# A change to a kernel

A Trainium2 kernel in raw Bass. Each change is traced through the code before it is run; then its result is given, and at the end why.

## The inputs

From the reference program:

~~~python
kernel_name = 'mk_sandwich_d1_jaxref_r4_19d24e'
~~~

The reference program's inputs, by name, type and shape:

~~~text
L0_attn_u: float32 [8, 512, 256]
L0_attn_in_proj_w: float32 [1024, 256]
L0_attn_out_proj_w: float32 [256, 512]
L0_attn_fwd_conv_w: float32 [512, 1, 4]
L0_attn_fwd_conv_b: float32 [512]
L0_attn_fwd_x_proj_w: float32 [96, 512]
L0_attn_fwd_dt_w: float32 [512, 64]
L0_attn_fwd_dt_b: float32 [512]
L0_attn_fwd_A_log: float32 [512, 16]
L0_attn_fwd_D: float32 [512]
L0_attn_bwd_conv_w: float32 [512, 1, 4]
L0_attn_bwd_conv_b: float32 [512]
L0_attn_bwd_x_proj_w: float32 [96, 512]
L0_attn_bwd_dt_w: float32 [512, 64]
L0_attn_bwd_dt_b: float32 [512]
L0_attn_bwd_A_log: float32 [512, 16]
L0_attn_bwd_D: float32 [512]
L0_ffn_w_gate: int32 [768, 256]
L0_ffn_w_up: int32 [768, 256]
L0_ffn_w_down: int32 [256, 768]
~~~

## The kernel

This version passes the check below. Parts that the changes do not touch are left out, as marked.

~~~python
from contextlib import ExitStack
import concourse.bass as bass
from concourse import mybir
F32 = mybir.dt.float32
I32 = mybir.dt.int32
ALU = mybir.AluOpType
ACT = mybir.ActivationFunctionType
P = 128
BATCH, L, D_MODEL = 8, 512, 256
D_INNER, N_STATE, DT_RANK, D_CONV = 512, 16, 64, 4
HIDDEN = 768
J = D_INNER // P
K_MODEL = D_MODEL // P
T = L // P
H = HIDDEN // P
PROJ = DT_RANK + 2 * N_STATE
BIAS_ROW = PROJ
PAD = D_CONV - 1
STEPS = 2 * N_STATE
SLOTS = STEPS * J
RING = 4
LN_EPS = 1e-5
# ... lines 23 to 83 stand in the diff
        self.number, self.i, self.step = number, i, step
        self.parity = number % 2
    def __add__(self, n):
        return Row(self.number + n, self.i, self.step)
    def count(self, per, more):
        fixed = per * self.number + more
        if self.i is None:
            return fixed if fixed > 0 else None
        return self.i * (per * self.step) + fixed
    def last(self):
# ... lines 94 to 135 stand in the diff
def walk(eng, engine, unit, piece, drain):
    mine = parts(engine)
    def iteration(row, tail, following):
        for slot in range(SLOTS):
            unit(row, slot)
            for _, name, arg, whose, part in (x for x in mine if x[0] == slot):
                if (whose != TAIL or tail) and (whose != NEXT or following):
                    piece(row + whose, name, arg, part)
        drain(row)
    for _, name, arg, whose, part in mine:
        if whose == NEXT:
            piece(Row(0), name, arg, part)
    iteration(Row(0), False, True)
    with eng.Fori(0, (BATCH - 2) // 2) as i:
        iteration(Row(1, i, 2), True, True)
        iteration(Row(2, i, 2), True, True)
    iteration(Row(BATCH - 1), True, False)
    for _, name, arg, whose, part in mine:
# ... lines 154 to 160 stand in the diff
            return ctx.enter_context(nc.sbuf_tensor(name, shape, dt))
        def sem(name):
            return ctx.enter_context(nc.semaphore(name))
        decay = ctx.enter_context(nc.psum_tensor("decay", [P, RING, L], F32))
        h_t = ctx.enter_context(nc.psum_tensor("h_t", [P, 2, D_INNER], F32))
        banks = ctx.enter_context(nc.psum_tensor("banks", [P, 2, 512], F32))
        w_in = sb("w_in", [P, K_MODEL, 2 * D_INNER])
        w_conv = sb("w_conv", [P, 2, J, D_CONV])
        b_conv = sb("b_conv", [P, 2, J])
        conv_diag = sb("conv_diag", [P, 2, J, D_CONV, P])
        w_skip = sb("w_skip", [P, 2, J])
        skip_diag = sb("skip_diag", [P, 2, J, P])
        w_xproj = sb("w_xproj", [P, 2, J, PROJ])
        w_dt = sb("w_dt", [PROJ + 1, 2, D_INNER])
        a_neg = sb("a_neg", [P, 2, J, N_STATE])
        w_out = sb("w_out", [P, J, D_MODEL])
        w_gate = sb("w_gate", [P, K_MODEL, HIDDEN])
        w_up = sb("w_up", [P, K_MODEL, HIDDEN])
        w_down = sb("w_down", [P, H, D_MODEL])
# ... lines 180 to 185 left out
        normed_t = sb("normed_t", [P, K_MODEL, L])
        stats = sb("stats", [P, T, 6])
# ... lines 188 to 190 left out
        x_in = sb("x_in", [P, 2, L + 2 * PAD])
        xc = sb("xc", [P, 2, J, L])
        proj = sb("proj", [PROJ + 1, 2, L])
        c_nat = sb("c_nat", [P, 2, 2, T, N_STATE])
        sp_e = sb("sp_e", [P, L])
        sp_log = sb("sp_log", [P, L])
        sp_w = sb("sp_w", [P, L])
        sp_relu = sb("sp_relu", [P, L])
        dt = sb("dt", [P, 2, J, L])
        dtx = sb("dtx", [P, 2, J, L])
        b_wide = sb("b_wide", [P, RING, L])
        drive = sb("drive", [P, RING, L])
# ... lines 203 to 205 left out
        hidden = sb("hidden", [P, H, L])
        gated_t = hidden[:, 0:J, :]
        gate_i32 = acc[:, :, :, :].rearrange("p a t d -> p (a t d)")[:, 0:K_MODEL * HIDDEN].bitcast(I32)
        up_i32 = acc[:, :, :, :].rearrange("p a t d -> p (a t d)")[:, K_MODEL * HIDDEN:2 * K_MODEL * HIDDEN].bitcast(I32)
        down_i32 = hidden[:, :, :].rearrange("p a b -> p (a b)")[:, 0:H * D_MODEL].bitcast(I32)
        b_rows = nc.dram_tensor("b_rows", (2, 2, N_STATE, L), F32, kind="Internal").ap()
        w_in_loaded, w_conv_loaded, w_rest_loaded, w_int_loaded = map(sem, ("w_in_loaded", "w_conv_loaded", "w_rest_loaded", "w_int_loaded"))
        ident_zeroed, ident_made, consts_made = map(sem, ("ident_zeroed", "ident_made", "consts_made"))
        rows_made, diag_made = map(sem, ("rows_made", "diag_made"))
        a_min, a_exp, a_made, int_cast = map(sem, ("a_min", "a_exp", "a_made", "int_cast"))
        x_loaded, x1_loaded, out_stored = map(sem, ("x_loaded", "x1_loaded", "out_stored"))
        decay_made, drive_made, scan_made = map(sem, ("decay_made", "drive_made", "scan_made"))
        reset_made = sem("reset_made")
        h_t_made, acc_made = map(sem, ("h_t_made", "acc_made"))
        b_wide_loaded = [sem(f"b_wide_loaded{k}") for k in range(RING)]
        b_stored = [sem(f"b_stored{r}") for r in range(2)]
# ... lines 222 to 228 stand in the diff
        BANK = lambda f: banks[:, f.bank, :]
        def emptied(eng, row, *needs, free=None):
            for k in range(2):
                uses = [f for f in (Fill(row, name, arg) for name, arg in needs) if f.bank == k]
# ... lines 233 to 239 stand in the diff
            def load_x(row):
                number = row.index()
                wait(sp, ln["in"]["normed"], row.count(1, 0))
                sp.dma_start(x[:, :, :], a["u"][bass.ds(number, 1)].rearrange("b (t p) d -> p (b t) d", p=P)).then_inc(x_loaded, 16)
            def load_x1(row):
                number = row.index()
                wait(sp, out_stored, row.count(32, 0))
                sp.dma_start(x1[:, :, :], a["u"][bass.ds(number, 1)].rearrange("b (t p) d -> p (b t) d", p=P)).then_inc(x1_loaded, 16)
            def load_b(row, step):
                r, n = divmod(step, N_STATE)
                if n == 0 and row.i is None:
                    sp.wait_ge(b_stored[r], row.count(16, 16))
                wait(sp, drive_made, row.count(SLOTS, J * (step - RING + 1)))
                sp.dma_start(b_wide[:, step % RING, :], b_rows[row.parity, r, n:n + 1, :].partition_broadcast(P)
                             ).then_inc(b_wide_loaded[step % RING], 16)
            sp.dma_start(x[:, :, :], a["u"][0:1].rearrange("b (t p) d -> p (b t) d", p=P)).then_inc(x_loaded, 16)
            sp.dma_start(w_in[:, :, :], a["in_proj_w"].rearrange("(k p) n -> p k n", p=P)).then_inc(w_in_loaded, 16)
            for r, d in enumerate(("fwd", "bwd")):
                sp.dma_start(w_xproj[:, r, :, :], a[f"{d}_x_proj_w"].rearrange("(j p) n -> p j n", p=P)).then_inc(w_rest_loaded, 16)
                sp.dma_start(w_dt[0:DT_RANK, r, :], a[f"{d}_dt_w"]).then_inc(w_rest_loaded, 16)
                sp.dma_start(w_dt[BIAS_ROW:BIAS_ROW + 1, r, :], a[f"{d}_dt_b"].rearrange("(o n) -> o n", o=1)).then_inc(w_rest_loaded, 16)
            sp.dma_start(w_out[:, :, :], a["out_proj_w"].rearrange("(j p) n -> p j n", p=P)).then_inc(w_rest_loaded, 16)
# ... lines 262 to 269 left out
            def piece(row, name, arg, part):
                if name == "x_proj":
                    emptied(sp, row, ("x_proj", arg))
                    for k in range(RING):
                        wait(sp, b_wide_loaded[k], row.count(16 * STEPS // RING, -16 * STEPS // RING))
                    sp.dma_start(b_rows[row.parity, arg], proj[DT_RANK:DT_RANK + N_STATE, arg, :]).then_inc(b_stored[arg], 16)
                if name == "gate":
                    load_x1(row)
                if name == "z" and arg == 0 and not row.last():
                    load_x(row + 1)
                if name == "down_proj":
                    number = row.index()
                    sp.wait_ge(ln["ffn"]["added"], row.count(2, arg + 1))
                    sp.dma_start(out[bass.ds(number, 1), arg * 2 * P:(arg + 1) * 2 * P, :].rearrange("b (t p) d -> p (b t) d", p=P),
                                 x1[:, 2 * arg:2 * arg + 2, :]).then_inc(out_stored, 16)
            walk(sp, "sp", unit, piece, lambda row: None)
            sp.wait_ge(out_stored, 32 * BATCH)
        @block.gpsimd
        def _(pool):
            pool.memset(ident[:, :], 0.0).then_inc(ident_zeroed, 1)
            pool.wait_ge(ident_zeroed, 1)
            pool.affine_select(out=ident[:, :], in_=ident[:, :], compare_op=ALU.not_equal, fill=1.0, base=0,
                               pattern=[[-1, P]], channel_multiplier=1).then_inc(ident_made, 1)
            pool.memset(eps[:, :], LN_EPS)
# ... lines 294 to 299 stand in the diff
                    for k in range(2):
                        pool.wait_ge(b_stored[k], (row + 1).count(16, 16))
# ... lines 302 to 315 stand in the diff
                wait(pool, drive_made, row.count(SLOTS, -SLOTS + SLOTS // 2 * (r + 1) - J + arg + 1))
                pool.wait_ge(dt_made, made)
                pool.tensor_tensor(dtx[:, r, arg, :], dt[:, r, arg, :], xc[:, r, arg, :], ALU.mult).then_inc(dtx_made, 1)
            walk(pool, "pool", unit, piece, lambda row: None)
        @block.scalar
        def _(act):
            for r, d in enumerate(("fwd", "bwd")):
                act.dma_start(w_conv[:, r, :, :], a[f"{d}_conv_w"]).then_inc(w_conv_loaded, 16)
                act.dma_start(b_conv[:, r, :], a[f"{d}_conv_b"]).then_inc(w_conv_loaded, 16)
                act.dma_start(w_skip[:, r, :], a[f"{d}_D"]).then_inc(w_conv_loaded, 16)
                act.dma_start(a_neg[:, r, :, :], a[f"{d}_A_log"].rearrange("(j p) n -> p j n", p=P)).then_inc(w_conv_loaded, 16)
            act.dma_start(gate_i32.rearrange("p (k n) -> p k n", k=K_MODEL), a["w_gate"].rearrange("(k p) n -> p k n", p=P)).then_inc(w_int_loaded, 16)
            act.dma_start(up_i32.rearrange("p (k n) -> p k n", k=K_MODEL), a["w_up"].rearrange("(k p) n -> p k n", p=P)).then_inc(w_int_loaded, 16)
            act.dma_start(down_i32.rearrange("p (i n) -> p i n", i=H), a["w_down"].rearrange("(i p) n -> p i n", p=P)).then_inc(w_int_loaded, 16)
# ... lines 330 to 334 left out
            def use_table(which):
                if which == "exp" and table[0] != "exp":
                    act.preload_act_table_set("natural_log_exp_and_others")
                table[0] = which
            def unit(row, slot):
                use_table("exp")
                step, j = divmod(slot, J)
                r, n = divmod(step, N_STATE)
                if n == 0:
# ... lines 344 to 350 stand in the diff
            def read_bank(row, name, arg):
                f = Fill(row, name, arg)
                act.wait_ge(bank_filled, f.filled())
                return f, bank_emptied[f.bank]
            def rstd_of(kind, count, tiles):
                use_table("exp")
                act.wait_ge(ln[kind]["mean"], count)
                act.activation(log_vars[kind][:, tiles], mean_vars[kind][:, tiles, 1], ACT.Ln, bias=eps[:, 0:1]).then_inc(ln[kind]["log"], 1)
                act.wait_ge(ln[kind]["log"], count)
                act.activation(rstds[kind][:, tiles], log_vars[kind][:, tiles], ACT.Exp, scale=-0.5).then_inc(ln[kind]["rstd"], 1)
            def piece(row, name, arg, part):
                if name in ("norm_in", "norm_x1"):
                    rstd_of(name[5:], row.count(1, 1), slice(0, T))
                elif name in ("out_proj", "down_proj"):
                    rstd_of("attn" if name == "out_proj" else "ffn", row.count(2, arg + 1), slice(2 * arg, 2 * arg + 2))
                elif name in ("x_t", "x1_t"):
                    f, done = read_bank(row, name, arg)
                    act.activation(normed_t[:, arg, :], BANK(f), ACT.Copy).then_inc(done, 1)
                elif name == "in_proj":
                    f, done = read_bank(row, name, arg)
                    act.activation(x_in[:, arg % 2, PAD:PAD + L], BANK(f), ACT.Copy).then_inc(done, 1)
                elif name in ("conv_fwd", "conv_bwd"):
                    r = int(name == "conv_bwd")
                    use_table("silu")
                    wait(act, dtx_made, row.count(2 * J, -J + J * r))
                    f, done = read_bank(row, name, arg)
                    act.activation(xc[:, r, arg, :], BANK(f), ACT.Silu, bias=b_conv[:, r, arg:arg + 1]).then_inc(done, 1)
                elif name == "x_proj":
                    wait(act, b_stored[arg], row.count(16, 0))
                    f, done = read_bank(row, name, arg)
                    act.activation(proj[0:PROJ, arg, :], banks[0:PROJ, f.bank, :], ACT.Copy).then_inc(done, 1)
                elif name == "c_t":
                    wait(act, acc_made, row.count(SLOTS, -SLOTS))
                    f, done = read_bank(row, name, arg)
# ... lines 385 to 387 left out
                elif name == "d_term":
                    if row.i is None and row.number == 0:
                        act.wait_ge(int_cast, 1)
                    f, done = read_bank(row, name, arg)
                    act.activation(acc[:, row.parity, arg, :], BANK(f), ACT.Copy).then_inc(done, 1)
                elif name in ("dt_fwd", "dt_bwd"):
                    r = int(name == "dt_bwd")
                    made = row.count(2 * J, J * r + arg + 1)
                    use_table("exp")
                    wait(act, dt_made, row.count(2 * J, J * r + arg))
                    f, done = read_bank(row, name, arg)
                    act.activation(sp_relu[:, :], BANK(f), ACT.Relu)
                    act.activation(sp_e[:, :], BANK(f), ACT.Abs).then_inc(done, 1)
                    act.wait_ge(done, f.emptied())
                    act.activation(sp_e[:, :], sp_e[:, :], ACT.Exp, scale=-1.0).then_inc(exp_made, 1)
                    act.wait_ge(exp_made, made)
                    act.activation(sp_w[:, :], sp_e[:, :], ACT.Copy, bias=1.0).then_inc(one_plus_made, 1)
                    act.activation(sp_log[:, :], sp_e[:, :], ACT.Ln, bias=1.0).then_inc(log_made, 1)
                elif name == "z":
                    wait(act, gated, row.count(T, 0))
                    use_table("silu")
                    f, done = read_bank(row, name, arg)
                    act.activation(z[:, arg, :], BANK(f), ACT.Silu).then_inc(done, 1)
                elif name == "gated_t":
                    f, done = read_bank(row, name, arg)
                    act.activation(gated_t[:, arg, :], BANK(f), ACT.Copy).then_inc(done, 1)
                elif name == "gate_proj":
                    use_table("silu")
                    f, done = read_bank(row, name, arg)
                    act.activation(hidden[:, arg, :], BANK(f), ACT.Silu, scale=SCALE).then_inc(done, 1)
# ... lines 418 to 427 stand in the diff
                wait(pe, acc_made, row.count(SLOTS, number + 1 - 2))
                for j in range(J):
                    last = pe.transpose(h_t[:, number % 2, j * P:(j + 1) * P], h[:, step % 2, j, t * P:(t + 1) * P], ident[:, :])
                last.then_inc(h_t_made, 1)
            def unit(row, slot):
                step, j = divmod(slot, J)
                if step:
                    transpose_step(row, step - 1, j)
            def drain(row):
                for t in range(T):
                    transpose_step(row, STEPS - 1, t)
            pe.wait_ge(ident_made, 1)
# ... lines 440 to 514 stand in the diff
            dve.memset(proj[BIAS_ROW:BIAS_ROW + 1, :, :], 1.0)
            dve.memset(w_dt[DT_RANK:PROJ, :, :], 0.0).then_inc(rows_made, 1)
            dve.wait_ge(w_conv_loaded, 16 * 8)
            dve.tensor_scalar(a_neg[:, :, :, :], a_neg[:, :, :, :], A_LOG_MAX, None, ALU.min).then_inc(a_min, 1)
            def weights():
                dve.wait_ge(ident_made, 1)
                for j in range(J):
                    for r in range(2):
                        for tap in range(D_CONV):
                            dve.tensor_scalar(conv_diag[:, r, j, tap, :], ident[:, :], w_conv[:, r, j, tap:tap + 1], None, ALU.mult)
                        last = dve.tensor_scalar(skip_diag[:, r, j, :], ident[:, :], w_skip[:, r, j:j + 1], None, ALU.mult)
                last.then_inc(diag_made, 1)
                dve.wait_ge(a_exp, 1)
                dve.tensor_scalar(a_neg[:, :, :, :], a_neg[:, :, :, :], -1.0, None, ALU.mult).then_inc(a_made, 1)
                dve.wait_ge(w_int_loaded, 16 * 3)
                flat = lambda w: w[:, :, :].rearrange("p a b -> p (a b)")
                dve.tensor_copy(flat(w_gate), gate_i32)
                dve.tensor_copy(flat(w_up), up_i32)
                dve.tensor_copy(flat(w_down), down_i32).then_inc(int_cast, 1)
            def scan(row, slot):
# ... lines 535 to 550 stand in the diff
                if n == 0:
                    emptied(dve, row, ("c_t", r), *([("d_term", t)] if step == 0 else []))
                dve.wait_ge(h_t_made, row.count(SLOTS, number + 1))
                if step:
                    dve.wait_ge(acc_made, row.count(SLOTS, number + 1 - T))
                dve.scalar_tensor_tensor(out=acc[:, row.parity, t, :], in0=h_t[:, number % 2, :], scalar=c_nat[:, row.parity, r, t, n:n + 1],
# ... lines 557 to 563 stand in the diff
                for t in range(T):
                    accumulate(row, STEPS - 1, t)
            def moments(kind, count, src, tiles):
                for k, t in enumerate(tiles):
                    last = dve.bn_stats(stats[:, t, :], src(k))
                last.then_inc(ln[kind]["stats"], 1)
                dve.wait_ge(ln[kind]["stats"], count)
                dve.memset(marker[:, :], 0.0)
                for t in tiles:
                    last = dve.bn_aggr(mean_vars[kind][:, t, :], stats[:, t, :])
                last.then_inc(ln[kind]["mean"], 1)
            def normalise(kind, count, src, tiles):
                dve.wait_ge(ln[kind]["rstd"], count)
                for k, t in enumerate(tiles):
                    last = dve.tensor_scalar(normed[:, t, :], src(k), mean_vars[kind][:, t, 0:1], rstds[kind][:, t:t + 1], ALU.subtract, ALU.mult)
                return last
            def piece(row, name, arg, part):
                if name == "norm_in":
                    if part == "stats":
                        dve.wait_ge(x_loaded, row.count(16, 16))
                        moments("in", row.count(1, 1), lambda t: x[:, t, :], range(T))
                        return
                    wait(dve, ln["ffn"]["added"], row.count(2, -2))
                    normalise("in", row.count(1, 1), lambda t: x[:, t, :], range(T)).then_inc(ln["in"]["normed"], 1)
                    if row.i is None and row.number == 0:
                        weights()
                elif name == "d_term":
                    pass
                elif name in ("dt_fwd", "dt_bwd"):
# ... lines 593 to 601 stand in the diff
                    for t in range(T):
                        dve.tensor_tensor(acc[:, row.parity, t, :], acc[:, row.parity, t, :], z[:, t, :], ALU.mult).then_inc(gated, 1)
                elif name in ("out_proj", "down_proj"):
                    kind = "attn" if name == "out_proj" else "ffn"
                    count = row.count(2, arg + 1)
                    tiles = range(2 * arg, 2 * arg + 2)
                    f = Fill(row, name, arg)
                    rows = lambda k: banks[:, f.bank, k * D_MODEL:(k + 1) * D_MODEL]
                    if part == "stats":
                        dve.wait_ge(bank_filled, f.filled())
                        moments(kind, count, rows, tiles)
                        return
                    normalise(kind, count, rows, tiles).then_inc(bank_emptied[f.bank], 1)
                    dve.wait_ge(bank_emptied[f.bank], f.emptied())
                    if name == "out_proj":
                        dve.wait_ge(x1_loaded, row.count(16, 16))
                    dve.tensor_tensor(x1[:, 2 * arg:2 * arg + 2, :], x1[:, 2 * arg:2 * arg + 2, :], normed[:, 2 * arg:2 * arg + 2, :], ALU.add
                                      ).then_inc(ln[kind]["added"], 1)
                elif name == "norm_x1":
                    if part == "stats":
                        dve.wait_ge(ln["attn"]["added"], row.count(2, 2))
                        moments("x1", row.count(1, 1), lambda t: x1[:, t, :], range(T))
                        return
                    normalise("x1", row.count(1, 1), lambda t: x1[:, t, :], range(T)).then_inc(ln["x1"]["normed"], 1)
                elif name == "up_proj":
                    f = Fill(row, name, arg)
                    dve.wait_ge(bank_filled, f.filled())
                    emptied(dve, row, ("gate_proj", arg))
                    dve.scalar_tensor_tensor(out=hidden[:, arg, :], in0=BANK(f), scalar=SCALE * SCALE, in1=hidden[:, arg, :],
                                             op0=ALU.mult, op1=ALU.mult).then_inc(bank_emptied[f.bank], 1)
# ... lines 632 to 662 left out
~~~

## The check

Each version is built for the chip and then run in the instruction-level simulator with its race detector on. The run must end, and the outputs must be finite and agree with the reference within bounds. A version can fail by a data race, a semaphore race, a deadlock, NaN or inf, wrong values, a read of memory that it has not written, or a refusal by the build. The simulator fills memory that was never written with NaN and refuses most reads of bytes that still belong to an earlier tile. The race detector takes semaphore waits and drains, with what follows from them, as order. Queue order serves between TensorE's matmuls and transposes, except in the row-tile case below; on another engine it does not order a compute instruction's write after an earlier compute instruction's read, whatever the distance. It also counts as data races, when nothing orders them, two engines on one PSUM bank and 32-partition quadrant, reads included; two matmuls from different row tiles of one tiling mode into one bank and quadrant; and two Pool instructions in which different Q7 cores both read or both write the same 16 partitions, the cores being counted from each operand's start partition. A wait on an engine's compute instruction covers its earlier compute instructions. Most reads of SBUF or PSUM bytes last written under another tensor's name are refused, padding included.

## Change 1, to the kernel above

~~~diff
--- before.py
+++ after.py
@@ -23,61 +23,90 @@
 SCALE = 1.0 / 127.0
 A_LOG_MAX = 84.0
 TAIL, HERE, NEXT = -1, 0, 1
+WORK = {"dt_bwd": (1, 1), "dt_fwd": (1, 1), "gated_t": (.5, 1), "out_proj": (4, 2), "z": (2, 1), "x1_t": (.5, 1),
+        "gate_proj": (2, 1), "up_proj": (2, 1), "down_proj": (6, 3), "x_t": (.5, 1), "in_proj": (2, 1),
+        "conv_fwd": (4, 2), "conv_bwd": (4, 2), "x_proj": (4, 2), "c_t": (.5, 1), "d_term": (2, 1)}
+ORDER = (
+    [("gate", 0, TAIL, 0), ("dt_bwd", 0, HERE, 1), ("gated_t", 0, TAIL, 4)] + [("gated_t", k, TAIL, 0) for k in range(1, J)]
+    + [("dt_bwd", 1, HERE, 0), ("out_proj", 0, TAIL, 0), ("dt_bwd", 2, HERE, 0), ("out_proj", 1, TAIL, 0), ("norm_x1", 0, TAIL, 0)]
+    + [("z", t, HERE, 0) for t in range(T)]
+    + [("x1_t", k, TAIL, 0) for k in range(K_MODEL)] + [("dt_bwd", 3, HERE, 0)]
+    + [(name, i + k, TAIL, 0) for i in range(0, H, 2) for name in ("gate_proj", "up_proj") for k in range(2)]
+    + [("down_proj", 0, TAIL, 0), ("down_proj", 1, TAIL, 0), ("norm_in", 0, NEXT, 0)]
+    + [("x_t", k, NEXT, 0) for k in range(K_MODEL)]
+    + [("in_proj", 0, NEXT, 0), ("in_proj", 1, NEXT, 0), ("conv_fwd", 0, NEXT, 0), ("conv_bwd", 0, NEXT, 0),
+       ("in_proj", 2, NEXT, 0), ("conv_fwd", 1, NEXT, 0), ("conv_bwd", 1, NEXT, 0), ("in_proj", 3, NEXT, 0),
+       ("conv_fwd", 2, NEXT, 0), ("conv_bwd", 2, NEXT, 0), ("conv_fwd", 3, NEXT, 0), ("conv_bwd", 3, NEXT, 0)]
+    + [("x_proj", r, NEXT, 0) for r in range(2)] + [("c_t", r, NEXT, 0) for r in range(2)]
+    + [(name, k, NEXT, 0) for k in range(J) for name in ("dt_fwd", "d_term")])
+SLOT_WORK = 1.06
+DT_GAP = 4
+NORM_GAP = {"norm_x1": (4, 4), "norm_in": (2, 5)}
+LAGS = {
+    "sp": {"": (4, {"gate": 0, "z": 0, "down_proj": 6})},
+    "act": {"": (4, {"norm_in": 4, "norm_x1": 4, "out_proj": 6, "down_proj": 6})},
+    "dve": {"stats": (2, {"norm_x1": 0, "norm_in": 0}),
+            "": (2, {"gate": 0, "norm_in": 3, "norm_x1": 3, "dt_fwd": 4, "dt_bwd": 4, "out_proj": 4, "down_proj": 4})},
+    "pool": {"": (8, {})},
+}
+PAIRED = {("z", 0): ("z", 1), ("z", 2): ("z", 3)}
+PAIRED |= {("conv_fwd", j): ("conv_bwd", j) for j in range(J)}
+PAIRED |= {("gate_proj", i): ("gate_proj", i + 1) for i in range(0, H, 2)}
+ON_VECTOR = ("out_proj", "down_proj", "up_proj")
 def pieces():
-    def at(name, whose, slots, fills=1):
-        return [(slot, name, arg, whose, fills) for arg, slot in enumerate(slots)]
-    out = at("gate", TAIL, [0], 0)
-    out += at("dt_bwd", HERE, [1, 3, 30, 56])
-    out += at("gated_t", TAIL, [5, 7, 9, 11])
-    out += at("out_proj", TAIL, [14, 16])
-    out += at("z", HERE, [18, 20, 22, 24])
-    out += at("norm_x1", TAIL, [21], 0)
-    out += at("x1_t", TAIL, [26, 28])
-    out += at("gate_proj", TAIL, [32, 34, 40, 42, 48, 50])
-    out += at("up_proj", TAIL, [36, 38, 44, 46, 52, 54])
-    out += at("down_proj", TAIL, [58, 60])
-    out += at("norm_in", NEXT, [62], 0)
-    out += at("x_t", NEXT, [67, 69])
-    out += at("in_proj", NEXT, [72, 74, 80, 86])
-    out += at("conv_fwd", NEXT, [76, 82, 88, 92])
-    out += at("conv_bwd", NEXT, [78, 84, 90, 94])
-    out += at("x_proj", NEXT, [97, 99])
-    out += at("c_t", NEXT, [101, 103])
-    out += at("dt_fwd", NEXT, [105, 109, 113, 117])
-    out += at("d_term", NEXT, [107, 111, 115, 119])
+    out, fills, done, last_dt, ready = [], [], 0.0, -DT_GAP, 0
+    last = {}
+    for name, arg, whose, first in ORDER:
+        if name in NORM_GAP or name == "gate":
+            slot = out[-1][0] + NORM_GAP[name][0] if name != "gate" else 0
+            ready = slot + NORM_GAP.get(name, (0, 0))[1]
+            last[name, arg] = slot
+            out.append((slot, name, arg, whose, 0))
+            continue
+        work, chunks = WORK[name]
+        if name in ("x1_t", "x_t"):
+            first = max(first, ready)
+        if name in ("dt_fwd", "dt_bwd"):
+            first = max(first, last_dt + DT_GAP)
+        if len(fills) > 1:
+            reader = "dve" if fills[-2][0] in ON_VECTOR else "act"
+            lag, by_name = LAGS[reader][""]
+            first = max(first, last[PAIRED.get(fills[-2], fills[-2])] + by_name.get(fills[-2][0], lag) - (RING if reader == "act" else 0))
+        for chunk in range(chunks):
+            done = max(done, first * SLOT_WORK)
+            slot = int(done / SLOT_WORK + 1e-6)
+            out.append((slot, name, arg, whose, chunk))
+            done += work / chunks
+        last[name, arg] = slot
+        fills.append((name, arg))
+        if name in ("dt_fwd", "dt_bwd"):
+            last_dt = slot
+    assert out[-1][0] < SLOTS, out[-1]
     return sorted(out, key=lambda x: x[0])
-LAGS = {
-    "pe": {"": (0, {})},
-    "sp": {"": (3, {"gate": 0, "z": 0, "down_proj": 5})},
-    "act": {"": (3, {"z0": 5, "z2": 5, "conv_fwd": 5, "gate_proj0": 5, "gate_proj2": 5, "gate_proj4": 5,
-                     "norm_in": 4, "norm_x1": 4, "out_proj": 5, "down_proj": 5})},
-    "dve": {"stats": (1, {"norm_x1": 0, "norm_in": 0}),
-            "": (2, {"gate": 0, "norm_in": 3, "norm_x1": 2, "dt_fwd": 3, "dt_bwd": 3, "out_proj": 3, "down_proj": 3})},
-    "pool": {"": (7, {})},
-}
 LAYERNORMS = ("in", "attn", "x1", "ffn")
 STATS = ("norm_in", "norm_x1", "out_proj", "down_proj")
+PIECES = pieces()
+FILLS = [x for x in PIECES if x[1] in WORK and x[4] == 0]
+LAST = {x[1:3]: x for x in PIECES}
 def parts(engine):
+    if engine == "pe":
+        return PIECES
     out = []
     for part, (lag, by_name) in LAGS[engine].items():
-        for slot, name, arg, whose, _ in PIECES:
-            if part and name not in STATS:
+        for slot, name, arg, whose, chunk in PIECES:
+            if (part and name not in STATS) or LAST[name, arg][4] != chunk:
                 continue
-            lag_here = by_name.get(f"{name}{arg}", by_name.get(name, lag))
-            out.append((min(slot + lag_here, SLOTS - 1), name, arg, whose, part))
+            slot = LAST[PAIRED.get((name, arg), (name, arg))][0] if engine == "act" else slot
+            out.append((min(slot + by_name.get(name, lag), SLOTS - 1), name, arg, whose, part))
     return sorted(out, key=lambda x: x[0])
-PIECES = pieces()
-def check_schedule():
-    fills = [x for x in PIECES if x[4]]
-    for first, again in zip(fills, fills[2:]):
-        name, arg = first[1:3]
-        engine = "dve" if name in ("out_proj", "down_proj", "up_proj") else "act"
-        slot = next(x[0] for x in parts(engine) if x[1:3] == (name, arg) and x[4] == "")
-        assert again[0] >= slot - (RING if engine == "act" else 0), (first, again)
-PER_ITERATION = sum(x[4] for x in PIECES)
-FILLS = {row: [x for x in PIECES if x[3] == row] for row in (TAIL, HERE, NEXT)}
-N_TAIL = sum(x[4] for x in FILLS[TAIL])
-N_NEXT = sum(x[4] for x in FILLS[NEXT])
+def fill_numbers():
+    order = [(0, x) for x in FILLS if x[3] == NEXT]
+    for it in range(BATCH):
+        order += [(it + x[3], x) for x in FILLS if 0 <= it + x[3] < BATCH]
+    order += [(BATCH - 1, x) for x in FILLS if x[3] == TAIL]
+    return {(row, *x[1:3]): n for n, (row, x) in enumerate(order)}
+FILL_NUMBERS = fill_numbers()
+PER_ITERATION = len(FILLS)
 assert PER_ITERATION % 2 == 0
 class Row:
     def __init__(self, number, i=None, step=0):
@@ -94,42 +123,18 @@
         return self.i is None and self.number == BATCH - 1
     def index(self):
         return self.number if self.i is None else self.i * self.step + self.number
-def fill_number(row, name, arg):
-    for at, x in enumerate(PIECES):
-        if x[1:3] == (name, arg):
-            break
-    whose = x[3]
-    before = sum(y[4] for y in PIECES[:at])
-    it = row + (-whose)
-    if it.i is None and it.number == -1:
-        before = sum(y[4] for y in PIECES[:at] if y[3] == NEXT)
-        return 0, before
-    if it.i is None and it.number == 0:
-        return 0, N_NEXT + sum(y[4] for y in PIECES[:at] if y[3] != TAIL)
-    if it.i is None and it.number == BATCH:
-        before = sum(y[4] for y in PIECES[:at] if y[3] == TAIL)
-        return 0, N_NEXT + PER_ITERATION * BATCH - N_TAIL - N_NEXT + before
-    if it.i is None and it.number == BATCH - 1:
-        before = sum(y[4] for y in PIECES[:at] if y[3] != NEXT)
-        return 0, N_NEXT + PER_ITERATION * it.number - N_TAIL + before
-    return PER_ITERATION, N_NEXT - N_TAIL + before, it
 class Fill:
     def __init__(self, row, name, arg):
-        got = fill_number(row, name, arg)
-        self.it = got[2] if len(got) == 3 else Row(0)
-        self.per, self.more = got[0], got[1]
-        number = self.more + self.per * self.it.number
-        self.bank = number % 2
-    def order(self):
-        return self.per * self.it.number + self.more
+        self.row = row
+        self.number = FILL_NUMBERS[row.number, name, arg]
+        self.bank = self.number % 2
+    def later(self, per_iteration):
+        return 0 if self.row.i is None else self.row.i * (per_iteration * self.row.step)
     def filled(self):
-        return self.it.count(self.per, self.more + 1)
+        return self.later(PER_ITERATION) + (self.number + 1)
     def emptied(self, after=1):
-        fixed = self.more + self.per * self.it.number
-        half = (fixed - self.bank) // 2 + after
-        if self.it.i is None or self.per == 0:
-            return half if half > 0 else None
-        return self.it.i * (self.per * self.it.step // 2) + half
+        half = self.number // 2 + after
+        return self.later(PER_ITERATION // 2) + half if half > 0 else None
 def wait(eng, semaphore, value):
     if value is not None:
         eng.wait_ge(semaphore, value)
@@ -154,7 +159,6 @@
         if whose == TAIL:
             piece(Row(BATCH - 1), name, arg, part)
 def build(nc, a, out):
-    check_schedule()
     ctx = ExitStack()
     with ctx:
         def sb(name, shape, dt=F32):
@@ -222,7 +226,7 @@
         bank_filled = sem("bank_filled")
         bank_emptied = [sem(f"bank_emptied{k}") for k in range(2)]
         correction_made, exp_made, log_made, one_plus_made = map(sem, ("correction_made", "exp_made", "log_made", "one_plus_made"))
-        dt_made, dtx_made = map(sem, ("dt_made", "dtx_made"))
+        softplus_summed, dt_made, dtx_made = map(sem, ("softplus_summed", "dt_made", "dtx_made"))
         gated = sem("gated")
         sig_made = sem("sig_made")
         ln = {k: {e: sem(f"ln_{k}_{e}") for e in ("stats", "mean", "log", "rstd", "normed", "added")} for k in LAYERNORMS}
@@ -233,7 +237,7 @@
                 if free is not None and free.bank == k:
                     wait(eng, bank_emptied[k], free.emptied(after=0))
                 elif uses:
-                    eng.wait_ge(bank_emptied[k], max(uses, key=Fill.order).emptied())
+                    eng.wait_ge(bank_emptied[k], max(uses, key=lambda f: f.number).emptied())
         block = ctx.enter_context(nc.Block())
         @block.sync
         def _(sp):
@@ -294,6 +298,8 @@
             pool.memset(x_in[:, :, 0:PAD], 0.0)
             pool.memset(x_in[:, :, L + PAD:L + 2 * PAD], 0.0).then_inc(consts_made, 1)
             def unit(row, slot):
+                if slot % 2:
+                    return
                 step, j = divmod(slot, J)
                 r = step // N_STATE
                 if slot == SLOTS - RING * J and not row.last():
@@ -302,14 +308,19 @@
                 if j == 0:
                     pool.wait_ge(b_wide_loaded[step % RING], row.count(16 * STEPS // RING, 16 * (step // RING + 1)))
                 if step % N_STATE == 0:
-                    pool.wait_ge(dtx_made, row.count(2 * J, J * r + j + 1))
-                wait(pool, scan_made, row.count(SLOTS, slot + 1 - RING))
-                pool.tensor_tensor(drive[:, slot % RING, :], dtx[:, r, j, :], b_wide[:, step % RING, :], ALU.mult).then_inc(drive_made, 1)
+                    pool.wait_ge(dtx_made, row.count(2 * J, J * r + j + 2))
+                wait(pool, scan_made, row.count(SLOTS, slot + 2 - RING))
+                at = slot % RING
+                pool.tensor_tensor(drive[:, at:at + 2, :], dtx[:, r, j:j + 2, :],
+                                   b_wide[:, step % RING, :].unsqueeze(1).broadcast_to([P, 2, L]), ALU.mult).then_inc(drive_made, 2)
             def piece(row, name, arg, part):
                 if name not in ("dt_fwd", "dt_bwd"):
                     return
                 r = int(name == "dt_bwd")
                 made = row.count(2 * J, J * r + arg + 1)
+                pool.wait_ge(log_made, made)
+                pool.tensor_tensor(sp_log[:, :], sp_log[:, :], sp_relu[:, :], ALU.add).then_inc(softplus_summed, 1)
+                pool.wait_ge(softplus_summed, made)
                 pool.wait_ge(correction_made, made)
                 wait(pool, decay_made, row.count(SLOTS, -SLOTS + SLOTS // 2 * (r + 1) - J + arg + 1))
                 pool.tensor_tensor(dt[:, r, arg, :], sp_log[:, :], sp_w[:, :], ALU.subtract).then_inc(dt_made, 1)
@@ -344,7 +355,7 @@
                     act.wait_ge(dt_made, row.count(2 * J, J * r + j + 1))
                 if slot == 0 and row.i is None and row.number == 0:
                     act.wait_ge(a_made, 1)
-                wait(act, scan_made, row.count(SLOTS, slot + 1 - RING))
+                wait(act, scan_made, row.count(SLOTS, slot + 1 - RING + (slot + 1) % 2))
                 lo = 1 - r
                 act.activation(decay[:, slot % RING, lo:lo + L - 1], dt[:, r, j, lo:lo + L - 1], ACT.Exp,
                                scale=a_neg[:, r, j, n:n + 1]).then_inc(decay_made, 1)
@@ -418,10 +429,6 @@
             walk(act, "act", unit, piece, lambda row: None)
         @block.tensor
         def _(pe):
-            def fill_bank(row, name, arg, *needs):
-                f = Fill(row, name, arg)
-                emptied(pe, row, *needs, free=f)
-                return f
             def transpose_step(row, step, t):
                 number = J * step + t
                 pe.wait_ge(scan_made, row.count(SLOTS, J * step + J))
@@ -440,75 +447,79 @@
             pe.wait_ge(consts_made, 1)
             pe.wait_ge(rows_made, 1)
             pe.wait_ge(w_in_loaded, 16)
-            def piece(row, name, arg, part):
+            def piece(row, name, arg, chunk):
+                if name not in WORK:
+                    return
+                chunks = WORK[name][1]
+                f = Fill(row, name, arg)
+                needs = {
+                    "in_proj": [("x_t", k) for k in range(K_MODEL)],
+                    "conv_fwd": [("in_proj", arg)], "conv_bwd": [("in_proj", arg)],
+                    "x_proj": [("conv_bwd" if arg else "conv_fwd", j) for j in range(J)],
+                    "c_t": [("x_proj", arg)], "dt_fwd": [("x_proj", 0)], "dt_bwd": [("x_proj", 1)],
+                    "d_term": [("conv_bwd", j) for j in range(J)],
+                    "out_proj": [("gated_t", k) for k in range(J)],
+                    "gate_proj": [("x1_t", k) for k in range(K_MODEL)],
+                    "down_proj": [("up_proj", i) for i in range(H)],
+                }.get(name, [])
+                if chunk == 0:
+                    emptied(pe, row, *needs, free=f)
+                    if row.i is None and row.number == 0 and name == "conv_fwd":
+                        pe.wait_ge(diag_made, 1)
+                    if row.i is None and row.number == 0 and name == "x_proj":
+                        pe.wait_ge(w_rest_loaded, 16 * 7)
+                def products(pairs, into=None, span=None):
+                    into = BANK(f) if into is None else into
+                    lo, hi = span or (0, len(pairs))
+                    for k in range(lo, hi):
+                        last = pe.matmul(into, *pairs[k], start=(k == 0), stop=(k == len(pairs) - 1))
+                    return last
+                def share(n):
+                    return chunk * n // chunks, (chunk + 1) * n // chunks
                 if name in ("x_t", "x1_t"):
                     pe.wait_ge(ln["in" if name == "x_t" else "x1"]["normed"], row.count(1, 1))
-                    f = fill_bank(row, name, arg)
                     for t in range(T):
                         last = pe.transpose(banks[:, f.bank, t * P:(t + 1) * P], normed[:, t, arg * P:(arg + 1) * P], ident[:, :])
                 elif name == "in_proj":
-                    f = fill_bank(row, name, arg, *[("x_t", k) for k in range(K_MODEL)])
-                    for k in range(K_MODEL):
-                        last = pe.matmul(BANK(f), w_in[:, k, arg * P:(arg + 1) * P], normed_t[:, k, :], start=(k == 0), stop=(k == K_MODEL - 1))
+                    last = products([(w_in[:, k, arg * P:(arg + 1) * P], normed_t[:, k, :]) for k in range(K_MODEL)])
                 elif name in ("conv_fwd", "conv_bwd"):
-                    r = int(name == "conv_bwd")
-                    if row.i is None and row.number == 0 and arg == 0:
-                        pe.wait_ge(diag_made, 1)
-                    f = fill_bank(row, name, arg, ("in_proj", arg))
-                    for tap in range(D_CONV):
-                        at = tap if r == 0 else 2 * PAD - tap
-                        last = pe.matmul(BANK(f), conv_diag[:, r, arg, tap, :], x_in[:, arg % 2, at:at + L],
-                                         start=(tap == 0), stop=(tap == D_CONV - 1))
+                    last = products([(conv_diag[:, 0, arg, tap, :], x_in[:, arg % 2, tap:tap + L]) if name == "conv_fwd" else
+                                     (conv_diag[:, 1, arg, tap, :], x_in[:, arg % 2, 2 * PAD - tap:2 * PAD - tap + L])
+                                     for tap in range(D_CONV)], span=share(D_CONV))
                 elif name == "x_proj":
-                    if row.i is None and row.number == 0:
-                        pe.wait_ge(w_rest_loaded, 16 * 7)
-                    f = fill_bank(row, name, arg, *[("conv_bwd" if arg else "conv_fwd", j) for j in range(J)])
-                    for j in range(J):
-                        last = pe.matmul(banks[0:PROJ, f.bank, :], w_xproj[:, arg, j, :], xc[:, arg, j, :], start=(j == 0), stop=(j == J - 1))
+                    last = products([(w_xproj[:, arg, j, :], xc[:, arg, j, :]) for j in range(J)], banks[0:PROJ, f.bank, :], share(J))
                 elif name == "c_t":
-                    f = fill_bank(row, name, arg, ("x_proj", arg))
                     for t in range(T):
                         last = pe.transpose(banks[:, f.bank, t * PROJ:(t + 1) * PROJ], proj[0:PROJ, arg, t * P:(t + 1) * P], ident[0:PROJ, 0:PROJ])
                 elif name in ("dt_fwd", "dt_bwd"):
                     r = int(name == "dt_bwd")
-                    f = fill_bank(row, name, arg, ("x_proj", r))
-                    last = pe.matmul(BANK(f), w_dt[:, r, arg * P:(arg + 1) * P], proj[:, r, :], start=True, stop=True)
+                    last = products([(w_dt[:, r, arg * P:(arg + 1) * P], proj[:, r, :])])
                 elif name == "d_term":
-                    f = fill_bank(row, name, arg, *[("conv_bwd", j) for j in range(J)])
                     for j in range(J):
-                        for r in range(2):
-                            last = pe.matmul(banks[:, f.bank, j * P:(j + 1) * P], xc[:, r, j, arg * P:(arg + 1) * P], skip_diag[:, r, j, :],
-                                             start=(r == 0), stop=(r == 1))
+                        last = products([(xc[:, r, j, arg * P:(arg + 1) * P], skip_diag[:, r, j, :]) for r in range(2)],
+                                        banks[:, f.bank, j * P:(j + 1) * P])
                 elif name == "z":
-                    f = fill_bank(row, name, arg)
-                    for k in range(K_MODEL):
-                        last = pe.matmul(BANK(f), normed_t[:, k, arg * P:(arg + 1) * P], w_in[:, k, D_INNER:2 * D_INNER],
-                                         start=(k == 0), stop=(k == K_MODEL - 1))
+                    last = products([(normed_t[:, k, arg * P:(arg + 1) * P], w_in[:, k, D_INNER:2 * D_INNER]) for k in range(K_MODEL)])
                 elif name == "gated_t":
                     pe.wait_ge(gated, row.count(T, T))
-                    f = fill_bank(row, name, arg)
                     for t in range(T):
                         last = pe.transpose(banks[:, f.bank, t * P:(t + 1) * P], acc[:, row.parity, t, arg * P:(arg + 1) * P], ident[:, :])
                 elif name == "out_proj":
-                    f = fill_bank(row, name, arg, *[("gated_t", k) for k in range(J)])
-                    for t in (2 * arg, 2 * arg + 1):
-                        for k in range(J):
-                            last = pe.matmul(banks[:, f.bank, (t % 2) * D_MODEL:(t % 2 + 1) * D_MODEL], gated_t[:, k, t * P:(t + 1) * P],
-                                             w_out[:, k, :], start=(k == 0), stop=(k == J - 1))
+                    t = 2 * arg + chunk
+                    last = products([(gated_t[:, k, t * P:(t + 1) * P], w_out[:, k, :]) for k in range(J)],
+                                    banks[:, f.bank, chunk * D_MODEL:(chunk + 1) * D_MODEL])
                 elif name in ("gate_proj", "up_proj"):
-                    f = fill_bank(row, name, arg, *[("x1_t", k) for k in range(K_MODEL)])
                     w = w_gate if name == "gate_proj" else w_up
-                    for k in range(K_MODEL):
-                        last = pe.matmul(BANK(f), w[:, k, arg * P:(arg + 1) * P], normed_t[:, k, :], start=(k == 0), stop=(k == K_MODEL - 1))
+                    last = products([(w[:, k, arg * P:(arg + 1) * P], normed_t[:, k, :]) for k in range(K_MODEL)])
                 elif name == "down_proj":
-                    f = fill_bank(row, name, arg, *[("up_proj", i) for i in range(H)])
-                    for t in (2 * arg, 2 * arg + 1):
-                        for i in range(H):
-                            last = pe.matmul(banks[:, f.bank, (t % 2) * D_MODEL:(t % 2 + 1) * D_MODEL], hidden[:, i, t * P:(t + 1) * P],
-                                             w_down[:, i, :], start=(i == 0), stop=(i == H - 1))
-                else:
-                    return
-                last.then_inc(bank_filled, 1)
+                    lo, hi = share(2 * H)
+                    for k in range(2):
+                        t, span = 2 * arg + k, (max(lo - k * H, 0), min(hi - k * H, H))
+                        if span[0] < span[1]:
+                            last = products([(hidden[:, i, t * P:(t + 1) * P], w_down[:, i, :]) for i in range(H)],
+                                            banks[:, f.bank, k * D_MODEL:(k + 1) * D_MODEL], span)
+                if chunk == chunks - 1:
+                    last.then_inc(bank_filled, 1)
             walk(pe, "pe", unit, piece, drain)
         @block.vector
         def _(dve):
@@ -535,16 +546,18 @@
                 step, j = divmod(slot, J)
                 r, n = divmod(step, N_STATE)
                 bank = slot % RING
-                dve.wait_ge(decay_made, row.count(SLOTS, slot + 1))
+                dve.wait_ge(decay_made, row.count(SLOTS, slot + 2))
                 if n == 0:
                     first = 0 if r == 0 else L - 1
-                    dve.memset(decay[:, bank, first:first + 1], 0.0).then_inc(reset_made, 1)
-                    dve.wait_ge(reset_made, row.count(2 * J, J * r + j + 1))
-                dve.wait_ge(drive_made, row.count(SLOTS, slot + 1))
+                    dve.memset(decay[:, bank:bank + 2, first:first + 1], 0.0).then_inc(reset_made, 1)
+                    dve.wait_ge(reset_made, row.count(J, (J * r + j) // 2 + 1))
+                dve.wait_ge(drive_made, row.count(SLOTS, slot + 2))
                 wait(dve, h_t_made, row.count(SLOTS, J * (step - 1)))
-                order = slice(0, L) if r == 0 else slice(L - 1, None, -1)
-                dve.tensor_tensor_scan(h[:, step % 2, j, order], decay[:, bank, order], drive[:, bank, order], 0.0,
-                                       ALU.mult, ALU.add).then_inc(scan_made, 1)
+                def pair(buffer, at):
+                    flat = buffer[:, at:at + 2, :].rearrange("p j t -> p (j t)")
+                    return flat if r == 0 else flat[:, ::-1]
+                dve.tensor_tensor_scan(pair(h[:, step % 2], j), pair(decay, bank), pair(drive, bank), 0.0,
+                                       ALU.mult, ALU.add).then_inc(scan_made, 2)
             def accumulate(row, step, t):
                 r, n = divmod(step, N_STATE)
                 number = J * step + t
@@ -557,7 +570,8 @@
                                          in1=acc[:, row.parity, t, :], op0=ALU.mult, op1=ALU.add).then_inc(acc_made, 1)
             def unit(row, slot):
                 step, j = divmod(slot, J)
-                scan(row, slot)
+                if slot % 2 == 0:
+                    scan(row, slot)
                 if step:
                     accumulate(row, step - 1, j)
             def drain(row):
@@ -593,9 +607,8 @@
                     r = int(name == "dt_bwd")
                     made = row.count(2 * J, J * r + arg + 1)
                     dve.wait_ge(one_plus_made, made)
-                    dve.wait_ge(log_made, made)
-                    dve.scalar_tensor_tensor(out=sp_w[:, :], in0=sp_w[:, :], scalar=1.0, in1=sp_e[:, :], op0=ALU.subtract, op1=ALU.subtract)
-                    dve.tensor_tensor(sp_log[:, :], sp_log[:, :], sp_relu[:, :], ALU.add).then_inc(correction_made, 1)
+                    dve.scalar_tensor_tensor(out=sp_w[:, :], in0=sp_w[:, :], scalar=1.0, in1=sp_e[:, :], op0=ALU.subtract, op1=ALU.subtract
+                                             ).then_inc(correction_made, 1)
                 elif name == "gate":
                     emptied(dve, row, *[("z", t) for t in range(T)])
                     dve.wait_ge(acc_made, row.count(SLOTS, SLOTS))
~~~

### Trace

1. Hunks in order.
 - Schedule: `pieces()` now computes slots from `ORDER`, `WORK`, `NORM_GAP` and `LAGS`, fills may have several chunks, `parts` is rewritten and `check_schedule` is gone.
 - `FILL_NUMBERS` and `Fill` replace `fill_number`; they set `banks` parity and the `bank_filled` and `bank_emptied` values.
 - New semaphore `softplus_summed`; `emptied` picks its maximum by `f.number`.
 - Pool: drives made in pairs (`drive_made` +2), and the `sp_log`+`sp_relu` sum moves here.
 - ACT: `scan_made` threshold rounded up to a pair.
 - PE: `piece` rewritten with chunks and `products`.
 - DVE: paired scan (`scan_made` +2), paired reset, scan on even slots only, softplus sum removed.

2. Paired scan: does state leak from one channel block to the next? RING = J = 4, so bank = j. ACT writes `decay[:, slot % RING, lo:lo + L - 1]`, leaving element 0 (r=0) or 511 (r=1) alone. The memset of `bank:bank + 2` at n = 0 zeroes that element in both blocks, so the flattened scan restarts at the joint, forwards or with `[:, ::-1]`. `reset_made` goes 1, 2 (r=0, j=0 and 2), then 3, 4, and J per row matches `row.count(J, ...)`. Only `decay` is a PSUM input, one tensor, as the Trainium skill's PSUM page requires. Sound.

3. Does ACT overwrite a decay bank being scanned? Slot 4 waits for 4+1-4+1 = 2, slot 5 for 2, slot 126 for 124, slot 127 for 124. Pair (0,1) yields `scan_made` 2, so both banks are released before either is rewritten, and ACT is then on the other pair's banks. Pool at slot 4 waits for 4+2-4 = 2, which frees `drive` 0 and 1. At slot 126 it waits for 124. Closed by those two waits.

4. Softplus: Pool waits on `log_made`, which covers the earlier Relu on ACT. The sum increments `softplus_summed`, which Pool waits for before reading `sp_log`; `correction_made` covers `sp_w`. The next ACT write of `sp_relu`, `sp_e`, `sp_w` or `sp_log` follows `wait(act, dt_made, ...)`, and `dt_made` follows both. All operands are SBUF, legal for Pool. No race here.

5. Fill numbering: 4+4+2+4+2+6+6+2 = 30 for dt_bwd to down_proj, and 2+4+8+2+2+4+4 = 26 for x_t to d_term, so PER_ITERATION = 56, even, and the parity is the same in every iteration of the Fori. The assert passes.

6. Slots run by hand, in work units with 1.06 per slot:
 - dt_bwd 0: slot 1, done 2.06. gated_t 0: first 4, done 4.24 to 4.74, slot 4. gated_t 1, 2, 3: slots 4, 4, 5, done 6.24.
 - dt_bwd 1: first 5; 6.24/1.06 = 5.89, slot 5, done 7.24.
 - out_proj 0: chunk 0 at 6.83, slot 6, done 9.24; chunk 1 at 8.72, slot 8, done 11.24.
 - dt_bwd 2: first 9; 10.60, slot 10, done 12.24.
 - out_proj 1: `fills[-2]` is out_proj 0, read by DVE with lag 4, so first = 8+4 = 12, done = 12.72. Chunk 0 slot 12, done 14.72; chunk 1 at 13.89, slot 13.
 - norm_x1: `out[-1][0] + NORM_GAP[name][0]` = 13+4 = 17.
 
7. Is DVE's order right at slot 17? `LAGS["dve"]` lists `"stats"` first and `""` second. In `parts` the outer loop is over those, so every stats entry is appended before every `""` entry. norm_x1 stats has lag 0: slot 17. out_proj 1 in `""` takes its last chunk's slot 13 (the `LAST` filter) plus 4: slot 17. The result is `sorted(out, key=lambda x: x[0])`, stable on the slot alone, so norm_x1 stats comes first, then the out_proj 1 normalise.

8. What does each do? norm_x1 stats: `dve.wait_ge(ln["attn"]["added"], row.count(2, 2))`. The printed `ln[kind]["added"]` increment sits after `normalise(...)` in the out_proj branch of the same DVE `piece`, one per arg. out_proj 0 runs at DVE slot 8+4 = 12. For TAIL row 0 (inside Fori, `Row(1, i, 2)` plus -1, i = 0) the wait asks for 2 while only out_proj 0 has added 1. The second increment is the very next piece on the same queue. DVE therefore waits for its own later instruction. In the Fori's first trip this is the first TAIL use, since `iteration(Row(0), False, True)` skips TAIL pieces.

9. Could another place supply the increment? `"added"` for `attn` is incremented only in that branch among the printed lines; Pool, ACT and PE never touch it. The old schedule had norm_x1 at 21 and out_proj 1 at 16+3 = 19, so it was ordered; the removed `check_schedule` tested only bank reuse and would not have looked at this. The hang is followed through.

10. Remaining schedule, briefly. z at 15, 17, 19, 21; x1_t at 23; down_proj 1 ends at 57; norm_in at 59, whose stats wait only on `x_loaded`. x_t at 64; conv_bwd 3 ends at 100; x_proj chunks at 102, 104 and 106, 108; c_t at 110; the last d_term at 123 < 128, so the assert holds. Pool's `b_stored` wait is at slot 112. PE's last x_proj chunk at 108 and ACT's copy at 112 need scans only up to slot 109, already available. The part of SP's `unit` that places `load_b` is left out, so its position is not judged. Iteration 0 uses these NEXT and HERE pieces and shows no stall in the printed lines.

11. Chunked products: `start=(k == 0)` and `stop` use the whole list's index, so a group continues over its chunks. The PE transposes between chunks write `h_t`, a different PSUM tensor, and no other fill is issued on that bank between chunks. down_proj with H = 6 has spans 0-4, 4-8, 8-12; the middle one finishes tile 0 (4-6) before starting tile 1 (0-2), so the second start on the same bank comes after tile 0 is complete. Sound.

12. Weighing: the data paths of the paired scan, Pool sum and chunked fills close. The tie at DVE slot 17 puts norm_x1's wait ahead of the only instruction that can satisfy it, on every schedule. Once DVE stops, scans stop, and ACT, Pool and PE stall. The forecast is a hang in the first Fori trip, at row 0's norm_x1.

Verdict before the run: it deadlocks (chance of passing: 4 in 100).

### Result

The version deadlocked.

~~~text
DeadlockException: Deadlock detected!
simulate(): machine quiescent with 19 timeline(s) still parked — deadlock:
  Core 0: DVE waits for an instruction of its own.
  The program has branches, so an instruction said to be still to come may never run.
  Core 0: DVE is stuck at I-10102 (BNStats, kernel.py:582): ln_attn_added (Sem151) is 1 and must be >= 2. DVE I-10054 (TensorTensor, kernel.py:631) adds 1 on each pass of its loop, and DVE is stuck in that loop at I-10102; 7 more instruc
~~~

## Trying a fix

Steps 7 and 8 found it: BNStats is norm_x1's moments, ln_attn_added is 1 of 2, and I-10054 supplies the rest; the message is cut. At slot 59, moments("in") also overwrites stats without waiting for ffn's bn_aggr, so it needs a wait.

~~~diff
--- before.py
+++ after.py
@@ -42,5 +42,5 @@
 SLOT_WORK = 1.06
 DT_GAP = 4
-NORM_GAP = {"norm_x1": (4, 4), "norm_in": (2, 5)}
+NORM_GAP = {"norm_x1": (5, 4), "norm_in": (2, 5)}
 LAGS = {
     "sp": {"": (4, {"gate": 0, "z": 0, "down_proj": 6})},
@@ -596,4 +596,5 @@
                     if part == "stats":
                         dve.wait_ge(x_loaded, row.count(16, 16))
+                        wait(dve, ln["ffn"]["mean"], row.count(2, -2))
                         moments("in", row.count(1, 1), lambda t: x[:, t, :], range(T))
                         return
~~~

norm_x1 moves to slot 18, behind the out_proj 1 add at 17; its normalise at 21 still precedes x1_t at PE slot 23, so no fill moves. The ffn mean wait asks for 2 at row 2, already issued by down_proj 1, earlier in the tie at 59. Its count cannot hang. Remaining risk: races in the new paired or chunked code, which the hang kept from running through the loop. Chance of passing: 70 in 100.

The patched version passed the check.

The run confirms that the two hunks together pass the check; the patched version was not run on a chip. They cure the hang and keep the change, giving up one slot before `norm_x1`. The `mean` wait's need was not tested alone. "I-10054 supplies the rest" is false: it comes before the stuck I-10102, so it is likely `out_proj` 0's add, already made. A tie-break in `parts` could also mend the hang.

## Why change 1 failed

An in-order queue cannot pass its own wait: the message shows it, and the Trainium skill gives VectorE a strict FIFO. A chip would hang too (not run). Before the change the stats stood at 21, behind the normalise at 16 + 3 = 19.

For `stats`, the check's rule is that DVE queue order does not order a write after an earlier read. Before the change, `down_proj` 1's moments and `down_proj` 0's normalise shared slot 61, in that order, and the latter's wait on its own `bank_emptied` covered the read before `norm_in` at 62.

The trace in hindsight. The forecast was right; steps 6 to 8 decided it, and their numbers stand.

One omission: step 10 notes "whose stats wait only on `x_loaded`" and goes no further, though `down_proj` 1's `bn_aggr` reads `stats` just before `norm_in`'s `bn_stats` overwrites it. By the check's rule that is a likely race. No run showed it: the deadlock came first, and the patched version has the wait. `load_b`'s placement, which step 10 leaves open, did not keep the patched version from passing.

To carry over. When a change generates a schedule, lay out each in-order queue with its lags and tie-breaks, and check that every wait on that engine's own semaphore comes after the increment it needs, equal slots included. Check too which such waits ordered the reuse of a buffer before the pieces moved.
